# A change to a kernel

A Trainium2 kernel in Tile. Each change is traced through the code before it is run; then its result is given, and at the end why.

## The inputs

From the reference program:

~~~python
kernel_name = 'mk_seq_postln_d1_jaxref_r8_d99791'
_drawn_inputs = setup_inputs
def setup_inputs(seed: int=0):
    np.random.seed(seed)
    _w = jnp.asarray
    def _L0_attn_setup():
        import jax, jax.numpy as jnp
        import numpy as np
        D_MODEL = 128
        N_HEADS = 16
        HEAD_DIM = D_MODEL // N_HEADS
        SCALE = HEAD_DIM ** (-0.5)
        MIN_VAL = jnp.finfo(jnp.float32).min
        def _split_heads(y):
            B, T, _ = y.shape
            return y.reshape(B, T, N_HEADS, HEAD_DIM).transpose(0, 2, 1, 3)
        key = jax.random.key(seed)
        ks = jax.random.split(key, 7)
        B, T = (1, 256)
        s = D_MODEL ** (-0.5)
        return {'x': jax.random.normal(ks[0], (B, T, D_MODEL), dtype=jnp.float32), 'Wq': jax.random.normal(ks[1], (D_MODEL, D_MODEL), dtype=jnp.float32) * s, 'Wk1': jax.random.normal(ks[2], (D_MODEL, D_MODEL), dtype=jnp.float32) * s, 'Wk2': jax.random.normal(ks[3], (D_MODEL, D_MODEL), dtype=jnp.float32) * s, 'Wv': jax.random.normal(ks[4], (D_MODEL, D_MODEL), dtype=jnp.float32) * s, 'Wo': jax.random.normal(ks[5], (D_MODEL, D_MODEL), dtype=jnp.float32) * s, 'lambda_logit': jnp.zeros((N_HEADS,), dtype=jnp.float32)}
    _L0_attn_in = _L0_attn_setup()
    def _L0_ffn_setup():
        import jax, jax.numpy as jnp
        import numpy as np
        E = 8
        K = 2
        D = 128
        H = 4 * D
        EPS = 1e-05
        TEMP = 1.5
        key = jax.random.key(seed)
        ks = jax.random.split(key, 6)
        B, T = (2, 256)
        x = jax.random.normal(ks[0], (B, T, D), dtype=jnp.float32)
        gamma = jnp.ones((D,), dtype=jnp.float32)
        beta = jnp.zeros((D,), dtype=jnp.float32)
        router_w = jax.random.normal(ks[1], (E, D), dtype=jnp.float32) * 0.02
        W1 = jax.random.normal(ks[2], (E, D, H), dtype=jnp.float32) * 0.02
        W2 = jax.random.normal(ks[3], (E, H, D), dtype=jnp.float32) * 0.02
        return {'x': x, 'gamma': gamma, 'beta': beta, 'router_w': router_w, 'W1': W1, 'W2': W2}
    _L0_ffn_in = _L0_ffn_setup()
    _d = {'L0_attn_x': _L0_attn_in['x'], 'L0_attn_Wq': _L0_attn_in['Wq'], 'L0_attn_Wk1': _L0_attn_in['Wk1'], 'L0_attn_Wk2': _L0_attn_in['Wk2'], 'L0_attn_Wv': _L0_attn_in['Wv'], 'L0_attn_Wo': _L0_attn_in['Wo'], 'L0_attn_lambda_logit': _L0_attn_in['lambda_logit'], 'L0_ffn_gamma': _L0_ffn_in['gamma'], 'L0_ffn_beta': _L0_ffn_in['beta'], 'L0_ffn_router_w': _L0_ffn_in['router_w'], 'L0_ffn_W1': _L0_ffn_in['W1'], 'L0_ffn_W2': _L0_ffn_in['W2']}
    _x0 = _d['L0_attn_x']
    _d['L0_attn_x'] = jax.random.normal(jax.random.fold_in(jax.random.key(seed), 1), (8, 512, 128), dtype=_x0.dtype)
    del _x0
    return _d
def setup_inputs(seed=0):
    import zlib
    import numpy as np
    out = dict(_drawn_inputs(seed))
    spreads = {'L0_attn_lambda_logit': (0.0, 0.8), 'L0_ffn_gamma': (1.0, 0.6), 'L0_ffn_beta': (0.0, 0.8)}
    factors = {'L0_ffn_router_w': 8.0, 'L0_ffn_W1': 8.0, 'L0_ffn_W2': 8.0}
    for name, (base, spread) in spreads.items():
        noise = np.random.default_rng([zlib.crc32(name.encode()), seed]).standard_normal(out[name].shape)
        drawn = base * np.exp(spread * noise) if base else spread * noise
        out[name] = jnp.asarray(drawn.astype(out[name].dtype))
    for name, factor in factors.items():
        out[name] = (out[name] * factor).astype(out[name].dtype)
    return out
~~~

## The kernel

This version passes the check below.

~~~python
from collections import deque
from contextlib import ExitStack
import concourse.bass as bass
import concourse.tile as tile
from concourse import mybir
from concourse.masks import make_causal_mask, make_identity
from concourse._compat import with_exitstack
F32 = mybir.dt.float32
BF16 = mybir.dt.bfloat16
AF = mybir.ActivationFunctionType
ALU = mybir.AluOpType
AX = mybir.AxisListType
PSUM = bass.MemoryType.PSUM
@with_exitstack
def kernel_body(
    ctx: ExitStack,
    tc: tile.TileContext,
    x: bass.AP,
    wq: bass.AP,
    wk: bass.AP,
    wv: bass.AP,
    wo: bass.AP,
    lam: bass.AP,
    gamma: bass.AP,
    beta: bass.AP,
    rw: bass.AP,
    w1: bass.AP,
    w2: bass.AP,
    out: bass.AP,
):
    nc = tc.nc
    P = 128
    B, T, D = x.shape
    H = lam.shape[0]
    HD = D // H
    NP = H // 2
    NG = H // 4
    Q = 32
    NJ = T // Q
    JT = P // Q
    E, _, FF = w1.shape
    NT = T // P
    NB = B * NT
    NF = FF // P
    SCALE = float(HD) ** -0.5
    EPS = 1e-5
    TEMP = 1.5
    NEG = -1e30
    const = ctx.enter_context(tc.tile_pool(name="const", bufs=1))
    ident = const.tile([P, P], F32, name="ident")
    make_identity(nc, ident)
    identb = const.tile([P, P], BF16, name="identb")
    make_identity(nc, identb)
    maskb = const.tile([P, P], BF16, name="maskb")
    make_causal_mask(nc, maskb, NEG)
    nhalf = const.tile([P, NT], F32, name="nhalf")
    nc.gpsimd.memset(nhalf, -0.5)
    rank = const.tile([P, NT, E], F32, name="rank")
    for e in range(E):
        nc.gpsimd.memset(rank[:, :, e : e + 1], float(E - e))
    gam = const.tile([P, 1], F32, name="gam")
    bet = const.tile([P, 1], F32, name="bet")
    rw_sb = const.tile([P, E], F32, name="rw_sb")
    w1_sb = const.tile([P, E, FF], F32, name="w1_sb")
    w2_sb = const.tile([P, E, NF, D], F32, name="w2_sb")
    lg = const.tile([P, NB, E], F32, name="lg")
    wd = const.tile([P, NB, E], F32, name="wd")
    def rstd_of(pool, mv, n, tag):
        ve = pool.tile([P, n], F32, tag=f"{tag}_ve", name=f"{tag}_ve")
        nc.vector.tensor_scalar(ve, mv[:, :, 1], EPS, None, ALU.add)
        rs = pool.tile([P, n], F32, tag=f"{tag}_rs", name=f"{tag}_rs")
        nc.gpsimd.tensor_tensor(rs, ve, nhalf[:, :n], ALU.pow)
        return rs
    def stats_of(pool, src, mv, tag):
        st = pool.tile([P, 6], F32, tag=f"{tag}_st", name=f"{tag}_st")
        nc.vector.bn_stats(st, src)
        nc.vector.bn_aggr(mv, st)
    with ExitStack() as actx:
        aw = actx.enter_context(tc.tile_pool(name="aw", bufs=1))
        xp = actx.enter_context(tc.tile_pool(name="xp", bufs=2))
        qkp = actx.enter_context(tc.tile_pool(name="qkp", bufs=2))
        ep = actx.enter_context(tc.tile_pool(name="ep", bufs=3))
        ap_ = actx.enter_context(tc.tile_pool(name="ap", bufs=2))
        tp = actx.enter_context(tc.tile_pool(name="tp", bufs=2))
        op = actx.enter_context(tc.tile_pool(name="op", bufs=1))
        sp = actx.enter_context(tc.tile_pool(name="sp", bufs=4))
        bp = actx.enter_context(tc.tile_pool(name="bp", bufs=3))
        ps_s = actx.enter_context(tc.tile_pool(name="ps_s", bufs=2, space=PSUM))
        ps_t = actx.enter_context(tc.tile_pool(name="ps_t", bufs=1, space=PSUM))
        ps_o = actx.enter_context(tc.tile_pool(name="ps_o", bufs=1, space=PSUM))
        ps_m = actx.enter_context(tc.tile_pool(name="ps_m", bufs=2, space=PSUM))
        rp = actx.enter_context(tc.tile_pool(name="rp", bufs=2))
        hp = actx.enter_context(tc.tile_pool(name="hp", bufs=2))
        yp = actx.enter_context(tc.tile_pool(name="yp", bufs=2))
        stage = ep.tile([P, 2, NP, 128], F32, tag="et", name="stage")
        wqp = stage[:, 0].rearrange("p a (b c) -> p a b c", b=2)
        wkp = stage[:, 1].rearrange("p a (b s c) -> p a b s c", b=2, s=2)
        wq_sb = aw.tile([P, D], F32, name="wq_sb")
        wk_sb = aw.tile([P, 2, D], F32, name="wk_sb")
        wv_sb = aw.tile([P, D], F32, name="wv_sb")
        won = aw.tile([P, D], F32, name="won")
        wo_sb = aw.tile([P, 4, D], F32, name="wo_sb")
        nlam = aw.tile([P, NG], F32, name="nlam")
        hm = aw.tile([P, 4], F32, name="hm")
        hms = aw.tile([P, 4], F32, name="hms")
        hsel = aw.tile([P, 4, NG], F32, name="hsel")
        i4 = aw.tile([P, 4, Q], BF16, name="i4")
        mk = aw.tile([P, Q], BF16, name="mk")
        junk = aw.tile([P, T], F32, name="junk")
        xts = {}
        def load_x(b):
            xt = xp.tile([P, NT, D], F32, tag="xt", name=f"xt_{b}")
            nc.sync.dma_start(xt, x[b].rearrange("(c p) d -> p c d", p=P))
            xts[b] = xt
        load_x(0)
        nc.scalar.dma_start(wqp.rearrange("p a b c -> p a (b c)"), wq)
        nc.sync.dma_start(wkp.rearrange("p a b s c -> p a (b s c)"), wk)
        nc.scalar.dma_start(wv_sb, wv)
        for h in range(4):
            nc.scalar.dma_start(
                nlam[Q * h : Q * h + Q, :],
                lam.rearrange("(g h) -> h g", h=4)[h].partition_broadcast(Q),
            )
        for g in range(NG):
            nc.sync.dma_start(
                won[32 * g : 32 * g + 32, :],
                wo.rearrange("(j r) g e -> j r g e", r=32)[:, 0:HD, g, :],
            )
        nc.scalar.dma_start(gam, gamma.unsqueeze(1))
        nc.scalar.dma_start(bet, beta.unsqueeze(1))
        nc.scalar.dma_start(rw_sb, rw)
        nc.gpsimd.memset(hsel, 1.0)
        for low in (True, False):
            nc.gpsimd.affine_select(
                out=hsel,
                in_=hsel,
                pattern=[[-HD if low else HD, 4], [-32 if low else 32, NG]],
                compare_op=ALU.is_ge,
                fill=0.0,
                base=0 if low else HD - 1,
                channel_multiplier=1 if low else -1,
            )
        nc.vector.tensor_reduce(hm, hsel, AX.X, ALU.max)
        nc.vector.tensor_scalar_mul(hms, hm, SCALE)
        for g in range(NG):
            r = slice(32 * g, 32 * g + 32)
            nc.vector.tensor_copy(i4[r], identb[r, r].unsqueeze(1).to_broadcast([32, 4, Q]))
            nc.vector.tensor_copy(mk[r], maskb[r, r])
        nc.vector.tensor_copy(wq_sb.rearrange("p (a b d) -> p a b d", a=NP, b=2), wqp[:, :, :, 0:HD])
        for s in range(2):
            nc.vector.tensor_copy(
                wk_sb[:, s].rearrange("p (a b d) -> p a b d", a=NP, b=2), wkp[:, :, :, s, 0:HD]
            )
        nc.scalar.activation(nlam, nlam, AF.Sigmoid)
        nc.vector.tensor_scalar_mul(nlam, nlam, -1.0)
        for h in range(4):
            nc.vector.tensor_scalar_mul(wo_sb[:, h, :], won, hm[:, h : h + 1])
        qkv = {}
        kept = {}
        def kept_of(b):
            if b not in kept:
                kept[b] = (
                    rp.tile([P, NT, D], F32, tag="x1", name=f"x1_{b}"),
                    rp.tile([P, NT, P], F32, tag="xnT", name=f"xnT_{b}"),
                )
            return kept[b]
        def projection_tasks(b):
            xT = xp.tile([P, NT, P], F32, tag="xT", name=f"xT_{b}")
            qs = qkp.tile([P, T], F32, tag="qs", name=f"qs_{b}")
            qb = qkp.tile([P, NJ, 4, Q], F32, tag="qb", name=f"qb_{b}")
            kT = qkp.tile([P, 2, T], F32, tag="kT", name=f"kT_{b}")
            vt = qkp.tile([P, NT, D], F32, tag="vt", name=f"vt_{b}")
            qkv[b] = (qb, kT, vt)
            xTf = xT.rearrange("p c t -> p (c t)")
            def transpose_x():
                pm = ps_m.tile([P, NT, P], F32, tag="pm", name=f"pmx_{b}")
                for c in range(NT):
                    nc.tensor.transpose(pm[:, c, :], xts[b][:, c, :], ident)
                nc.vector.tensor_copy(xT, pm)
            def project_q():
                pm = ps_m.tile([P, T], F32, tag="pm", name=f"pmq_{b}")
                nc.tensor.matmul(pm, lhsT=wq_sb, rhs=xTf, start=True, stop=True)
                nc.vector.tensor_copy(qs, pm)
                for h in range(4):
                    nc.gpsimd.tensor_scalar(
                        qb[:, :, h, :],
                        qs.rearrange("p (j q) -> p j q", q=Q),
                        hms[:, h : h + 1],
                        1.0,
                        ALU.mult,
                        ALU.mult,
                    )
            def project_k(s):
                pm = ps_m.tile([P, T], F32, tag="pm", name=f"pmk_{b}_{s}")
                nc.tensor.matmul(pm, lhsT=wk_sb[:, s, :], rhs=xTf, start=True, stop=True)
                nc.scalar.copy(kT[:, s, :], pm)
            def project_v():
                pm = ps_m.tile([P, NT, D], F32, tag="pm", name=f"pmv_{b}")
                for c in range(NT):
                    nc.tensor.matmul(pm[:, c, :], lhsT=xT[:, c, :], rhs=wv_sb, start=True, stop=True)
                nc.vector.tensor_copy(vt, pm)
            return [transpose_x, project_q, lambda: project_k(0), lambda: project_k(1), project_v]
        class Unit:
            def __init__(self, b, j, blk):
                self.b, self.j, self.blk = b, j, blk
                self.L = (j + 1) * Q
                self.n = -(-self.L // P)
                self.i, self.jj = j // JT, j % JT
                self.early = self.L <= T // 2
                self.slots = [(gp, None) for gp in range(2)] if self.early else [
                    (gp, s) for gp in range(2) for s in range(2)
                ]
                self.pieces = [(0, 1), (2, 3)] if self.early else [(g,) for g in range(NG)]
                self.nm = sp.tile([P, NG, 2], F32, tag="nm", name=f"nm_{b}_{j}")
                self.et = ep.tile([P, NG, 2, T], F32, tag="et", name=f"et_{b}_{j}")
                self.at = self.aT = self.c2 = None
            def scores(self, slot):
                gp, s = slot
                qb, kT, _ = qkv[self.b]
                L, j = self.L, self.j
                sc = ps_s.tile([P, 2, T], F32, tag="sc", name=f"sc_{self.b}_{j}_{gp}_{s}")
                for si in range(2) if s is None else (s,):
                    lo = 0 if s is not None else si * (T // 2)
                    for gi in range(2):
                        r = slice(32 * (2 * gp + gi), 32 * (2 * gp + gi) + 32)
                        nc.tensor.matmul(
                            sc[:, gi, lo : lo + L],
                            lhsT=qb[r, j].rearrange("p h q -> p (h q)"),
                            rhs=kT[r, si, :L],
                            start=True,
                            stop=False,
                        )
                    for gi in range(2):
                        r = slice(32 * (2 * gp + gi), 32 * (2 * gp + gi) + 32)
                        nc.tensor.matmul(
                            sc[:, gi, lo + L - Q : lo + L],
                            lhsT=i4[r].rearrange("p h q -> p (h q)"),
                            rhs=mk[r],
                            start=False,
                            stop=True,
                        )
                return sc
            def maxima(self, slot, sc):
                gp, s = slot
                g = slice(2 * gp, 2 * gp + 2)
                if s is None:
                    nc.vector.tensor_reduce(
                        self.nm[:, g, :],
                        sc.rearrange("p g (s l) -> p g s l", s=2)[:, :, :, : self.L],
                        AX.X,
                        ALU.max,
                        negate=True,
                    )
                else:
                    nc.vector.tensor_reduce(
                        self.nm[:, g, s], sc[:, :, : self.L], AX.X, ALU.max, negate=True
                    )
            def exps(self, slot, sc):
                gp, s = slot
                for gi in range(2):
                    g = 2 * gp + gi
                    for si in range(2) if s is None else (s,):
                        lo = 0 if s is not None else si * (T // 2)
                        nc.scalar.activation(
                            self.et[:, g, si, : self.L],
                            sc[:, gi, lo : lo + self.L],
                            AF.Exp,
                            bias=self.nm[:, g, si : si + 1],
                            accum_out=self.blk["sums"][:, si, self.jj, g : g + 1],
                        )
            def ratios(self):
                sums, jj = self.blk["sums"], self.jj
                r2 = sp.tile([P, NG], F32, tag="r2", name=f"r2_{self.b}_{self.j}")
                nc.vector.reciprocal(r2, sums[:, 1, jj, :])
                c1 = sp.tile([P, NG], F32, tag="c1", name=f"c1_{self.b}_{self.j}")
                nc.vector.tensor_mul(c1, sums[:, 0, jj, :], nlam)
                self.c2 = sp.tile([P, NG], F32, tag="c2", name=f"c2_{self.b}_{self.j}")
                nc.vector.tensor_mul(self.c2, c1, r2)
            def combine(self, piece):
                if self.at is None:
                    self.ratios()
                    self.at = ap_.tile([P, NG, T], F32, tag="at", name=f"at_{self.b}_{self.j}")
                L = self.L
                for g in piece:
                    nc.vector.scalar_tensor_tensor(
                        self.at[:, g, :L],
                        self.et[:, g, 1, :L],
                        self.c2[:, g : g + 1],
                        self.et[:, g, 0, :L],
                        ALU.mult,
                        ALU.add,
                    )
                if piece[-1] == 1:
                    nc.vector.tensor_reduce(
                        self.blk["den"][:, self.jj, 0:2],
                        self.at[:, 0:2, :L],
                        AX.X,
                        ALU.add,
                        apply_absolute_value=True,
                    )
            def magnitudes(self, piece):
                for g in piece:
                    if g >= 2:
                        nc.scalar.activation(
                            junk[:, : self.L],
                            self.at[:, g, : self.L],
                            AF.Abs,
                            accum_out=self.blk["den"][:, self.jj, g : g + 1],
                        )
            def widths(self):
                return [min(P, self.L - P * kb) for kb in range(self.n)]
            def transposes(self, piece):
                pt = ps_t.tile([P, 4, P], F32, tag="pt", name=f"pt_{self.b}_{self.j}_{piece[0]}")
                for x_, g in enumerate(piece):
                    for kb, kw in enumerate(self.widths()):
                        nc.tensor.transpose(
                            pt[:kw, x_ * self.n + kb, :],
                            self.at[:, g, kb * P : kb * P + kw],
                            ident,
                        )
                return pt
            def evacuate(self, piece, pt):
                if self.aT is None:
                    self.aT = tp.tile(
                        [P, NG, NT, P], F32, tag="aT", name=f"aT_{self.b}_{self.j}"
                    )
                n, w = self.n, self.widths()
                g = slice(piece[0], piece[-1] + 1)
                src = pt[:, : len(piece) * n, :].rearrange("p (g n) q -> p g n q", n=n)
                full = n if w[-1] == P else n - 1
                if full:
                    nc.scalar.copy(self.aT[:, g, :full, :], src[:, :, :full, :])
                if full < n:
                    nc.scalar.copy(self.aT[: w[-1], g, full, :], src[: w[-1], :, full, :])
            def times_v(self):
                vt = qkv[self.b][2]
                if "po" not in self.blk:
                    self.blk["po"] = ps_o.tile([P, JT, P], F32, tag="po", name=f"po_{self.b}_{self.i}")
                for kb, kw in enumerate(self.widths()):
                    for g in range(NG):
                        nc.tensor.matmul(
                            self.blk["po"][32 * g : 32 * g + 32, self.jj, :],
                            lhsT=vt[:kw, kb, 32 * g : 32 * g + 32],
                            rhs=self.aT[:kw, g, kb, :],
                            start=(kb == 0),
                            stop=(kb == self.n - 1),
                        )
        def block_tasks(b, i, blk):
            n = b * NT + i
            s = {}
            x1, xnT = kept_of(b)
            def reciprocals():
                s["oraw"] = op.tile([P, JT, P], F32, tag="oraw", name=f"oraw_{n}")
                nc.scalar.copy(s["oraw"], blk["po"])
                dg = bp.tile([P, JT, NG], F32, tag="dg", name=f"dg_{n}")
                nc.vector.scalar_tensor_tensor(
                    dg, blk["sums"][:, 0], 1e-6, blk["den"], ALU.mult, ALU.max
                )
                rd = bp.tile([P, JT, NG], F32, tag="rd", name=f"rd_{n}")
                nc.vector.reciprocal(rd, dg)
                s["rexp"] = op.tile([P, JT, NG, 32], F32, tag="rexp", name=f"rexp_{n}")
                nc.gpsimd.tensor_copy(s["rexp"], rd.unsqueeze(3).to_broadcast([P, JT, NG, 32]))
            def normalise():
                pm = ps_m.tile([P, JT, P], F32, tag="pm", name=f"pmr_{n}")
                for jj in range(JT):
                    nc.tensor.transpose(
                        pm[:, jj, :], s["rexp"][:, jj].rearrange("p g r -> p (g r)"), ident
                    )
                s["on"] = op.tile([P, 4, JT, Q], F32, tag="on", name=f"on_{n}")
                nc.vector.tensor_mul(
                    s["on"].rearrange("p h j q -> p j h q"),
                    s["oraw"].rearrange("p j (h q) -> p j h q", q=Q),
                    pm.rearrange("p j (h q) -> p j h q", q=Q),
                )
            def project_out():
                pm = ps_m.tile([P, D], F32, tag="pm", name=f"pmo_{n}")
                for h in range(4):
                    nc.tensor.matmul(
                        pm,
                        lhsT=s["on"][:, h].rearrange("p j q -> p (j q)"),
                        rhs=wo_sb[:, h, :],
                        start=(h == 0),
                        stop=(h == 3),
                    )
                xa = bp.tile([P, D], F32, tag="xa", name=f"xa_{n}")
                nc.vector.tensor_add(xa, pm, xts[b][:, i, :])
                mv = bp.tile([P, 1, 2], F32, tag="mv1", name=f"mv1_{n}")
                stats_of(bp, xa, mv[:, 0, :], "l1")
                s["xa"], s["mv"], s["rs"] = xa, mv, rstd_of(bp, mv, 1, "l1")
            def first_norm():
                nc.vector.tensor_scalar(
                    x1[:, i, :], s["xa"], s["mv"][:, 0, 0:1], s["rs"], ALU.subtract, ALU.mult
                )
                mv = bp.tile([P, 1, 2], F32, tag="mv2", name=f"mv2_{n}")
                stats_of(bp, x1[:, i, :], mv[:, 0, :], "l2")
                s["mv2"], s["rs2"] = mv, rstd_of(bp, mv, 1, "l2")
            def second_norm():
                xh = bp.tile([P, D], F32, tag="xh", name=f"xh_{n}")
                nc.vector.tensor_scalar(
                    xh, x1[:, i, :], s["mv2"][:, 0, 0:1], s["rs2"], ALU.subtract, ALU.mult
                )
                pm = ps_m.tile([P, P], F32, tag="pm", name=f"pmn_{n}")
                nc.tensor.transpose(pm, xh, ident)
                nc.vector.tensor_scalar(xnT[:, i, :], pm, gam, bet, ALU.mult, ALU.add)
            def logits():
                pm = ps_m.tile([P, E], F32, tag="pm", name=f"pml_{n}")
                nc.tensor.matmul(pm, lhsT=xnT[:, i, :], rhs=rw_sb, start=True, stop=True)
                nc.vector.tensor_copy(lg[:, n, :], pm)
            return [reciprocals, normalise, project_out, first_norm, second_norm, logits]
        def router(n0, nn):
            sl = slice(n0, n0 + nn)
            shape = [P, nn, E]
            def small(tag):
                return bp.tile([P, NT], F32, tag=f"r_{tag}", name=f"r_{tag}_{n0}")[:, :nn]
            def wide(tag):
                return bp.tile([P, NT, E], F32, tag=f"r_{tag}", name=f"r_{tag}_{n0}")[:, :nn]
            def bc(t):
                return t.unsqueeze(2).to_broadcast(shape)
            def top(eq, tag):
                score, r, oh = wide(f"score{tag}"), small(f"rank{tag}"), wide(f"oh{tag}")
                nc.vector.tensor_mul(score, eq, rank[:, :nn])
                nc.vector.tensor_reduce(r, score, AX.X, ALU.max)
                nc.vector.tensor_tensor(oh, score, bc(r), ALU.is_equal)
                return oh
            m1, d1 = small("m1"), wide("d1")
            nc.vector.tensor_reduce(m1, lg[:, sl, :], AX.X, ALU.max)
            nc.vector.tensor_sub(d1, lg[:, sl, :], bc(m1))
            ex, sm, rc, pr = wide("ex"), small("sm"), small("rc"), wide("pr")
            nc.scalar.activation(ex, d1, AF.Exp, scale=1.0 / TEMP)
            nc.vector.tensor_reduce(sm, ex, AX.X, ALU.add)
            nc.vector.reciprocal(rc, sm)
            nc.vector.tensor_mul(pr, ex, bc(rc))
            eq1 = wide("eq1")
            nc.vector.tensor_single_scalar(eq1, d1, 0.0, ALU.is_equal)
            oh1 = top(eq1, "1")
            d2, m2, eq2 = wide("d2"), small("m2"), wide("eq2")
            nc.vector.scalar_tensor_tensor(d2, oh1, NEG, d1, ALU.mult, ALU.add)
            nc.vector.tensor_reduce(m2, d2, AX.X, ALU.max)
            nc.vector.tensor_tensor(eq2, d2, bc(m2), ALU.is_equal)
            oh2 = top(eq2, "2")
            both = wide("both")
            nc.vector.tensor_add(both, oh1, oh2)
            nc.vector.scalar_tensor_tensor(wd[:, sl, :], both, 0.5, pr, ALU.mult, ALU.mult)
        def expert_tasks(b, c0):
            CN = 2
            x1, xnT = kept_of(b)
            cs = slice(c0, c0 + CN)
            toks = xnT[:, cs, :].rearrange("p c t -> p (c t)")
            w = CN * P
            t = {}
            def hidden(e, half):
                if half == 0:
                    t["hT", e] = hp.tile([P, NF, w], F32, tag="hT", name=f"hT_{b}_{c0}_{e}")
                pz = ps_m.tile([P, NF // 2, w], F32, tag="pm", name=f"pz_{b}_{c0}_{e}_{half}")
                for k in range(NF // 2):
                    f = half * (NF // 2) + k
                    nc.tensor.matmul(
                        pz[:, k, :], lhsT=w1_sb[:, e, f * P : (f + 1) * P], rhs=toks, start=True, stop=True
                    )
                fs = slice(half * (NF // 2), (half + 1) * (NF // 2))
                th = hp.tile([P, NF // 2, w], F32, tag="th", name=f"th_{b}_{c0}_{e}_{half}")
                nc.scalar.activation(th, pz, AF.Tanh, scale=0.5)
                nc.vector.scalar_tensor_tensor(
                    t["hT", e][:, fs, :], th, 1.0, pz, ALU.add, ALU.mult
                )
            def outputs(e):
                if e == 0:
                    t["acc"] = yp.tile([P, CN, D], F32, tag="acc", name=f"acc_{b}_{c0}")
                    nc.gpsimd.tensor_scalar(t["acc"], x1[:, cs, :], 2.0, None, ALU.mult)
                acc, hT = t["acc"], t["hT", e]
                py = ps_m.tile([P, CN, D], F32, tag="pm", name=f"py_{b}_{c0}_{e}")
                for c in range(CN):
                    for f in range(NF):
                        nc.tensor.matmul(
                            py[:, c, :],
                            lhsT=hT[:, f, c * P : (c + 1) * P],
                            rhs=w2_sb[:, e, f, :],
                            start=(f == 0),
                            stop=(f == NF - 1),
                        )
                for c in range(CN):
                    n = b * NT + c0 + c
                    nc.vector.scalar_tensor_tensor(
                        acc[:, c, :], py[:, c, :], wd[:, n, e : e + 1], acc[:, c, :], ALU.mult, ALU.add
                    )
            def last_norm():
                acc = t["acc"]
                mv = yp.tile([P, CN, 2], F32, tag="mv3", name=f"mv3_{b}_{c0}")
                for c in range(CN):
                    stats_of(yp, acc[:, c, :], mv[:, c, :], "l3")
                t["mv"], t["rs"] = mv, rstd_of(yp, mv, CN, "l3")
            def store():
                ot = yp.tile([P, CN, D], F32, tag="ot", name=f"ot_{b}_{c0}")
                for c in range(CN):
                    nc.vector.tensor_scalar(
                        ot[:, c, :],
                        t["acc"][:, c, :],
                        t["mv"][:, c, 0:1],
                        t["rs"][:, c : c + 1],
                        ALU.subtract,
                        ALU.mult,
                    )
                nc.sync.dma_start(out[b].rearrange("(c p) d -> p c d", p=P)[:, cs, :], ot)
            tasks = [lambda: hidden(0, 0), lambda: hidden(0, 1)]
            for e in range(E):
                if e + 1 < E:
                    tasks.append(lambda e=e: hidden(e + 1, 0))
                    tasks.append(lambda e=e: hidden(e + 1, 1))
                tasks.append(lambda e=e: outputs(e))
            return tasks + [last_norm, store]
        for task in projection_tasks(0):
            task()
        misc, experts = deque(), deque()
        to_combine, to_transpose, to_evacuate, to_multiply = deque(), deque(), deque(), deque()
        def route(b, c0, cn):
            router(b * NT + c0, cn)
            for c in range(c0, c0 + cn, 2):
                experts.extend(expert_tasks(b, c))
        def after_blocks(u):
            u.times_v()
            if u.jj == JT - 1:
                tasks = block_tasks(u.b, u.i, u.blk)
                tasks[0]()
                misc.extend(tasks[1:])
                if u.i == NT - 1 or (u.b == B - 1 and u.i == 1):
                    c0 = 2 if u.b == B - 1 and u.i == NT - 1 else 0
                    misc.append(lambda: route(u.b, c0, u.i + 1 - c0))
        steps = 2 * (3 * E + 2) / (2 * NG * Q * NJ * (NJ + 1) / 2)
        due = 0.0
        def round_of(u=None, slot=None, left=1):
            nonlocal due
            sc = u.scores(slot) if u else None
            for _ in range(len(to_multiply)):
                after_blocks(to_multiply.popleft())
            for _ in range(len(to_evacuate)):
                v, piece, pt = to_evacuate.popleft()
                v.evacuate(piece, pt)
                v.magnitudes(piece)
                if piece[-1] == NG - 1:
                    to_multiply.append(v)
            for _ in range(len(to_transpose)):
                v, piece = to_transpose.popleft()
                to_evacuate.append((v, piece, v.transposes(piece)))
            if u:
                u.maxima(slot, sc)
            for _ in range(-(-len(to_combine) // left)):
                v, piece = to_combine.popleft()
                v.combine(piece)
                to_transpose.append((v, piece))
            if u:
                u.exps(slot, sc)
            if misc:
                misc.popleft()()
            if u:
                width = 2 * u.L * (2 if slot[1] is None else 1)
                due += width * steps * (1.15 if u.b < B - 1 else 1.6)
            else:
                due += 2
            while due >= 1 and experts:
                experts.popleft()()
                due -= 1
            due = min(due, 2.0)
        with tc.manual_schedule(
            engines={mybir.EngineType.PE, mybir.EngineType.DVE, mybir.EngineType.Activation}
        ):
            for b in range(B):
                if b == 0:
                    for e in range(E):
                        nc.sync.dma_start(w1_sb[:, e, :], w1[e])
                        nc.sync.dma_start(w2_sb[:, e], w2[e].rearrange("(c p) d -> p c d", p=P))
                for j in range(NJ):
                    if j % JT == 0:
                        blk = {
                            "sums": bp.tile([P, 2, JT, NG], F32, tag="sums", name=f"sums_{b}_{j}"),
                            "den": bp.tile([P, JT, NG], F32, tag="den", name=f"den_{b}_{j}"),
                        }
                    if b + 1 < B and j == 6:
                        load_x(b + 1)
                    if b + 1 < B and j == 8:
                        misc.extend(projection_tasks(b + 1))
                    u = Unit(b, j, blk)
                    for k, slot in enumerate(u.slots):
                        round_of(u, slot, len(u.slots) - k)
                    to_combine.extend((u, piece) for piece in u.pieces)
            while to_combine or to_transpose or to_evacuate or to_multiply or misc or experts:
                round_of(left=2)
def kernel(**inputs):
    import numpy as _np
    import concourse.bacc as _bacc
    import concourse.tile as _tile
    from concourse import mybir as _mybir
    from concourse.bass_utils import run_bass_kernel_spmd as _run
    a = {k: _np.asarray(v) for k, v in inputs.items()}
    x = a["L0_attn_x"]
    B, T, D = x.shape
    H = a["L0_attn_lambda_logit"].shape[0]
    HD = D // H
    def columns(first, second):
        w = _np.zeros((D, H // 2, 2, 2, 32), x.dtype)
        for s, m in enumerate((first, second)):
            w[:, :, :, s, :HD] = m.T.reshape(D, H // 2, 2, HD)
        return w.reshape(D, H // 2, 128)
    wo = _np.zeros((4, 32, H // 4, D), x.dtype)
    wo[:, :HD] = a["L0_attn_Wo"].T.reshape(H // 4, 4, HD, D).transpose(1, 2, 0, 3)
    arrays = {
        "x": x,
        "wq": columns(a["L0_attn_Wq"], a["L0_attn_Wq"]),
        "wk": columns(a["L0_attn_Wk1"], a["L0_attn_Wk2"]),
        "wv": a["L0_attn_Wv"].T,
        "wo": wo.reshape(128, H // 4, D),
        "lam": a["L0_attn_lambda_logit"],
        "gamma": a["L0_ffn_gamma"],
        "beta": a["L0_ffn_beta"],
        "rw": a["L0_ffn_router_w"].T,
        "w1": a["L0_ffn_W1"],
        "w2": a["L0_ffn_W2"],
    }
    arrays = {f"in_{k}_dram": _np.ascontiguousarray(v) for k, v in arrays.items()}
    nc = _bacc.Bacc("TRN2", target_bir_lowering=False, num_devices=1)
    args = [
        nc.dram_tensor(k, v.shape, _mybir.dt.from_np(v.dtype), kind="ExternalInput").ap()
        for k, v in arrays.items()
    ]
    args.append(nc.dram_tensor("out_0_dram", (B, T, D), _mybir.dt.float32, kind="ExternalOutput").ap())
    with _tile.TileContext(nc) as tc:
        kernel_body(tc, *args)
    r = _run(nc, [arrays], core_ids=[0])
    return r.results[0]["out_0_dram"]
~~~

## The check

Each version is built for the chip and then run in the instruction-level simulator with its race detector on. The run must end, and the outputs must be finite and agree with the reference within bounds. A version can fail by a data race, a semaphore race, a deadlock, NaN or inf, wrong values, a read of memory that it has not written, or a refusal by the build. The simulator fills memory that was never written with NaN and refuses most reads of bytes that still belong to an earlier tile. Tile gives a tile its slot at its first write; tiles of one tag take their slots in the order in which the code first writes them, while other ready work may be reordered; a deadlock over slots is found when the kernel is built.

## Change 1, to the kernel above

~~~diff
--- before.py
+++ after.py
@@ -176,29 +176,31 @@
                 pm = ps_m.tile([P, NT, P], F32, tag="pm", name=f"pmx_{b}")
                 for c in range(NT):
                     nc.tensor.transpose(pm[:, c, :], xts[b][:, c, :], ident)
-                nc.vector.tensor_copy(xT, pm)
+                on_dve.append(lambda: nc.vector.tensor_copy(xT, pm))
             def project_q():
                 pm = ps_m.tile([P, T], F32, tag="pm", name=f"pmq_{b}")
                 nc.tensor.matmul(pm, lhsT=wq_sb, rhs=xTf, start=True, stop=True)
-                nc.vector.tensor_copy(qs, pm)
-                for h in range(4):
-                    nc.gpsimd.tensor_scalar(
-                        qb[:, :, h, :],
-                        qs.rearrange("p (j q) -> p j q", q=Q),
-                        hms[:, h : h + 1],
-                        1.0,
-                        ALU.mult,
-                        ALU.mult,
-                    )
+                def spread():
+                    nc.vector.tensor_copy(qs, pm)
+                    for h in range(4):
+                        nc.gpsimd.tensor_scalar(
+                            qb[:, :, h, :],
+                            qs.rearrange("p (j q) -> p j q", q=Q),
+                            hms[:, h : h + 1],
+                            1.0,
+                            ALU.mult,
+                            ALU.mult,
+                        )
+                on_dve.append(spread)
             def project_k(s):
                 pm = ps_m.tile([P, T], F32, tag="pm", name=f"pmk_{b}_{s}")
                 nc.tensor.matmul(pm, lhsT=wk_sb[:, s, :], rhs=xTf, start=True, stop=True)
-                nc.scalar.copy(kT[:, s, :], pm)
+                on_act.append(lambda: nc.scalar.copy(kT[:, s, :], pm))
             def project_v():
                 pm = ps_m.tile([P, NT, D], F32, tag="pm", name=f"pmv_{b}")
                 for c in range(NT):
                     nc.tensor.matmul(pm[:, c, :], lhsT=xT[:, c, :], rhs=wv_sb, start=True, stop=True)
-                nc.vector.tensor_copy(vt, pm)
+                on_dve.append(lambda: nc.vector.tensor_copy(vt, pm))
             return [transpose_x, project_q, lambda: project_k(0), lambda: project_k(1), project_v]
         class Unit:
             def __init__(self, b, j, blk):
@@ -367,10 +369,12 @@
                         pm[:, jj, :], s["rexp"][:, jj].rearrange("p g r -> p (g r)"), ident
                     )
                 s["on"] = op.tile([P, 4, JT, Q], F32, tag="on", name=f"on_{n}")
-                nc.vector.tensor_mul(
-                    s["on"].rearrange("p h j q -> p j h q"),
-                    s["oraw"].rearrange("p j (h q) -> p j h q", q=Q),
-                    pm.rearrange("p j (h q) -> p j h q", q=Q),
+                on_dve.append(
+                    lambda: nc.vector.tensor_mul(
+                        s["on"].rearrange("p h j q -> p j h q"),
+                        s["oraw"].rearrange("p j (h q) -> p j h q", q=Q),
+                        pm.rearrange("p j (h q) -> p j h q", q=Q),
+                    )
                 )
             def project_out():
                 pm = ps_m.tile([P, D], F32, tag="pm", name=f"pmo_{n}")
@@ -382,31 +386,40 @@
                         start=(h == 0),
                         stop=(h == 3),
                     )
-                xa = bp.tile([P, D], F32, tag="xa", name=f"xa_{n}")
-                nc.vector.tensor_add(xa, pm, xts[b][:, i, :])
-                mv = bp.tile([P, 1, 2], F32, tag="mv1", name=f"mv1_{n}")
-                stats_of(bp, xa, mv[:, 0, :], "l1")
-                s["xa"], s["mv"], s["rs"] = xa, mv, rstd_of(bp, mv, 1, "l1")
+                def residual():
+                    xa = bp.tile([P, D], F32, tag="xa", name=f"xa_{n}")
+                    nc.vector.tensor_add(xa, pm, xts[b][:, i, :])
+                    mv = bp.tile([P, 1, 2], F32, tag="mv1", name=f"mv1_{n}")
+                    stats_of(bp, xa, mv[:, 0, :], "l1")
+                    s["xa"], s["mv"], s["rs"] = xa, mv, rstd_of(bp, mv, 1, "l1")
+                on_dve.append(residual)
             def first_norm():
-                nc.vector.tensor_scalar(
-                    x1[:, i, :], s["xa"], s["mv"][:, 0, 0:1], s["rs"], ALU.subtract, ALU.mult
+                def norm():
+                    nc.vector.tensor_scalar(
+                        x1[:, i, :], s["xa"], s["mv"][:, 0, 0:1], s["rs"], ALU.subtract, ALU.mult
+                    )
+                    mv = bp.tile([P, 1, 2], F32, tag="mv2", name=f"mv2_{n}")
+                    stats_of(bp, x1[:, i, :], mv[:, 0, :], "l2")
+                    s["mv2"], s["rs2"] = mv, rstd_of(bp, mv, 1, "l2")
+                on_dve.append(norm)
+            def second_norm():
+                def norm():
+                    s["xh"] = bp.tile([P, D], F32, tag="xh", name=f"xh_{n}")
+                    nc.vector.tensor_scalar(
+                        s["xh"], x1[:, i, :], s["mv2"][:, 0, 0:1], s["rs2"], ALU.subtract, ALU.mult
+                    )
+                on_dve.append(norm)
+            def turn():
+                pm = ps_m.tile([P, P], F32, tag="pm", name=f"pmn_{n}")
+                nc.tensor.transpose(pm, s["xh"], ident)
+                on_dve.append(
+                    lambda: nc.vector.tensor_scalar(xnT[:, i, :], pm, gam, bet, ALU.mult, ALU.add)
                 )
-                mv = bp.tile([P, 1, 2], F32, tag="mv2", name=f"mv2_{n}")
-                stats_of(bp, x1[:, i, :], mv[:, 0, :], "l2")
-                s["mv2"], s["rs2"] = mv, rstd_of(bp, mv, 1, "l2")
-            def second_norm():
-                xh = bp.tile([P, D], F32, tag="xh", name=f"xh_{n}")
-                nc.vector.tensor_scalar(
-                    xh, x1[:, i, :], s["mv2"][:, 0, 0:1], s["rs2"], ALU.subtract, ALU.mult
-                )
-                pm = ps_m.tile([P, P], F32, tag="pm", name=f"pmn_{n}")
-                nc.tensor.transpose(pm, xh, ident)
-                nc.vector.tensor_scalar(xnT[:, i, :], pm, gam, bet, ALU.mult, ALU.add)
             def logits():
                 pm = ps_m.tile([P, E], F32, tag="pm", name=f"pml_{n}")
                 nc.tensor.matmul(pm, lhsT=xnT[:, i, :], rhs=rw_sb, start=True, stop=True)
-                nc.vector.tensor_copy(lg[:, n, :], pm)
-            return [reciprocals, normalise, project_out, first_norm, second_norm, logits]
+                on_dve.append(lambda: nc.vector.tensor_copy(lg[:, n, :], pm))
+            return [reciprocals, normalise, project_out, first_norm, second_norm, turn, logits]
         def router(n0, nn):
             sl = slice(n0, n0 + nn)
             shape = [P, nn, E]
@@ -459,9 +472,11 @@
                     )
                 fs = slice(half * (NF // 2), (half + 1) * (NF // 2))
                 th = hp.tile([P, NF // 2, w], F32, tag="th", name=f"th_{b}_{c0}_{e}_{half}")
-                nc.scalar.activation(th, pz, AF.Tanh, scale=0.5)
-                nc.vector.scalar_tensor_tensor(
-                    t["hT", e][:, fs, :], th, 1.0, pz, ALU.add, ALU.mult
+                on_act.append(lambda: nc.scalar.activation(th, pz, AF.Tanh, scale=0.5))
+                on_dve_late.append(
+                    lambda: nc.vector.scalar_tensor_tensor(
+                        t["hT", e][:, fs, :], th, 1.0, pz, ALU.add, ALU.mult
+                    )
                 )
             def outputs(e):
                 if e == 0:
@@ -478,18 +493,24 @@
                             start=(f == 0),
                             stop=(f == NF - 1),
                         )
-                for c in range(CN):
-                    n = b * NT + c0 + c
-                    nc.vector.scalar_tensor_tensor(
-                        acc[:, c, :], py[:, c, :], wd[:, n, e : e + 1], acc[:, c, :], ALU.mult, ALU.add
-                    )
+                def weigh():
+                    for c in range(CN):
+                        n = b * NT + c0 + c
+                        nc.vector.scalar_tensor_tensor(
+                            acc[:, c, :], py[:, c, :], wd[:, n, e : e + 1], acc[:, c, :], ALU.mult, ALU.add
+                        )
+                on_dve.append(weigh)
             def last_norm():
+                on_dve.append(last_stats)
+            def last_stats():
                 acc = t["acc"]
                 mv = yp.tile([P, CN, 2], F32, tag="mv3", name=f"mv3_{b}_{c0}")
                 for c in range(CN):
                     stats_of(yp, acc[:, c, :], mv[:, c, :], "l3")
                 t["mv"], t["rs"] = mv, rstd_of(yp, mv, CN, "l3")
             def store():
+                on_dve.append(last_scale)
+            def last_scale():
                 ot = yp.tile([P, CN, D], F32, tag="ot", name=f"ot_{b}_{c0}")
                 for c in range(CN):
                     nc.vector.tensor_scalar(
@@ -508,8 +529,16 @@
                     tasks.append(lambda e=e: hidden(e + 1, 1))
                 tasks.append(lambda e=e: outputs(e))
             return tasks + [last_norm, store]
+        on_act, on_dve, on_dve_late = [], [], []
+        def run(steps):
+            now = list(steps)
+            steps.clear()
+            for step in now:
+                step()
         for task in projection_tasks(0):
             task()
+            run(on_dve)
+            run(on_act)
         misc, experts = deque(), deque()
         to_combine, to_transpose, to_evacuate, to_multiply = deque(), deque(), deque(), deque()
         def route(b, c0, cn):
@@ -527,47 +556,54 @@
                     misc.append(lambda: route(u.b, c0, u.i + 1 - c0))
         steps = 2 * (3 * E + 2) / (2 * NG * Q * NJ * (NJ + 1) / 2)
         due = 0.0
-        def round_of(u=None, slot=None, left=1):
+        def round_of(now=None, ahead=None):
             nonlocal due
-            sc = u.scores(slot) if u else None
             for _ in range(len(to_multiply)):
                 after_blocks(to_multiply.popleft())
+            if ahead:
+                ahead["sc"] = ahead["u"].scores(ahead["slot"])
             for _ in range(len(to_evacuate)):
                 v, piece, pt = to_evacuate.popleft()
                 v.evacuate(piece, pt)
                 v.magnitudes(piece)
                 if piece[-1] == NG - 1:
                     to_multiply.append(v)
+            run(on_act)
+            if now:
+                now["u"].maxima(now["slot"], now["sc"])
             for _ in range(len(to_transpose)):
                 v, piece = to_transpose.popleft()
                 to_evacuate.append((v, piece, v.transposes(piece)))
-            if u:
-                u.maxima(slot, sc)
+            run(on_dve)
+            left = now["left"] if now else 2
             for _ in range(-(-len(to_combine) // left)):
                 v, piece = to_combine.popleft()
                 v.combine(piece)
                 to_transpose.append((v, piece))
-            if u:
-                u.exps(slot, sc)
+            if now:
+                now["u"].exps(now["slot"], now["sc"])
+                if now["left"] == 1:
+                    to_combine.extend((now["u"], piece) for piece in now["u"].pieces)
+            run(on_dve_late)
             if misc:
                 misc.popleft()()
-            if u:
-                width = 2 * u.L * (2 if slot[1] is None else 1)
-                due += width * steps * (1.15 if u.b < B - 1 else 1.6)
+            if now:
+                width = 2 * now["u"].L * (2 if now["slot"][1] is None else 1)
+                due += width * steps * (1.15 if now["u"].b < B - 1 else 1.6)
             else:
-                due += 2
-            while due >= 1 and experts:
+                due += 1
+            if due >= 1 and experts:
                 experts.popleft()()
                 due -= 1
             due = min(due, 2.0)
         with tc.manual_schedule(
             engines={mybir.EngineType.PE, mybir.EngineType.DVE, mybir.EngineType.Activation}
         ):
+            for e in range(E):
+                nc.sync.dma_start(w1_sb[:, e, :], w1[e])
+                nc.sync.dma_start(w2_sb[:, e], w2[e].rearrange("(c p) d -> p c d", p=P))
+            last = None
             for b in range(B):
-                if b == 0:
-                    for e in range(E):
-                        nc.sync.dma_start(w1_sb[:, e, :], w1[e])
-                        nc.sync.dma_start(w2_sb[:, e], w2[e].rearrange("(c p) d -> p c d", p=P))
                 for j in range(NJ):
                     if j % JT == 0:
                         blk = {
@@ -580,10 +616,18 @@
                         misc.extend(projection_tasks(b + 1))
                     u = Unit(b, j, blk)
                     for k, slot in enumerate(u.slots):
-                        round_of(u, slot, len(u.slots) - k)
-                    to_combine.extend((u, piece) for piece in u.pieces)
-            while to_combine or to_transpose or to_evacuate or to_multiply or misc or experts:
-                round_of(left=2)
+                        ahead = {"u": u, "slot": slot, "left": len(u.slots) - k}
+                        if last is None:
+                            ahead["sc"] = u.scores(slot)
+                        else:
+                            round_of(last, ahead)
+                        last = ahead
+            round_of(last)
+            while (
+                to_combine or to_transpose or to_evacuate or to_multiply
+                or misc or experts or on_act or on_dve or on_dve_late
+            ):
+                round_of()
 def kernel(**inputs):
     import numpy as _np
     import concourse.bacc as _bacc
~~~

### Trace

1. Hunks in order.
- Projection tasks: PSUM evacuations of `xT`, `qs`/`qb`, `kT`, `vt` deferred to `on_dve`/`on_act`; tag `pm`.
- `normalise`, `project_out`, `first_norm`, `second_norm`: DVE parts deferred; new task `turn` holds the transpose; `logits` defers the copy into `lg`.
- `hidden`: Tanh to `on_act`, the `hT` product to `on_dve_late`; `outputs` defers `weigh`; `last_norm` and `store` deferred.
- New lists and `run`; batch 0 projections flushed after each task.
- `round_of(now, ahead)`: scores issued one round early (tag `sc`, 2 slots); at most one expert task per round.
- Driver: weight DMAs hoisted; `Unit` built one slot ahead; tail loop also drains the three lists.

2. Deferred writes against first reads. A task is popped at the end of round r. Its closures run in round r+1 at `run(on_act)`, `run(on_dve)`, `run(on_dve_late)`, all above the pops of r+1. So every chain (`xT` to `project_q`, `s["on"]` to `project_out`, `s["xh"]` to `turn`, `xnT` to `logits`, `lg` to `route`, `hT` to `outputs`) has the write traced before the read. `th` is written at `on_act`, read at `on_dve_late`. `last_norm` appends after `weigh` has already run. Closed by the position of the three `run` lines.

3. Tag `pm`, 2 slots, one bank each. A round first-writes at most one misc tile and one expert tile. Their readers sit in round r+1 before the pops, so round r+1's tiles reuse slots whose readers are already earlier in program order. `if due >= 1 and experts` keeps the count at two. PE after those writes waits on earlier DVE/ACT work, save where two `pt` tiles are written in one round.

4. Tag `sc`, 2 slots. Round r writes `ahead["sc"]` while `now["sc"]` is live. The third tile needs the slot of the previous round's `now`, whose `exps` ended that round. PSUM stays 4+1+1+2 = 8 banks.

5. Attention pipeline timing. Let R be the round where unit u has `now["left"] == 1`; its pieces enter `to_combine` after the combine loop, so combining starts at R+1, as before. Late units, left 4,3,2,1 with 4 pieces: ceil(4/4), ceil(3/3), ceil(2/2), 1, one piece per round. Each piece: combine r, transpose r+1, evacuate r+2. `pt` (1 slot): evacuation of the previous tile is traced at the top of the round, before the transposes.

6. Unequal neighbours. Unit j=7 (2 pieces) before j=8 (left 4): one, one, none. Unit j=15 (4 pieces) before j=0 of the next batch (left 2): ceil(4/2)=2 pieces in one round. Next round writes pt_A then pt_B with one slot; pt_B waits on the ACT evacuation of pt_A in the following round. Does ACT reach it? ACT first runs `exps` of the current round, which need `maxima` and `now["sc"]`; those scores were issued a round earlier, before pt_B. The evacuation then needs only pt_A.

7. What else does ACT meet before that evacuation? In round r: `exps`, then misc ACT work. `route` issues an Exp that depends on DVE ops traced in round r after `run(on_dve_late)`; those DVE closures read `pm` tiles written in round r-1, before pt_B. In r+1, `after_blocks` comes first: `times_v` on PE, behind pt_B, and if `jj == 3`, `reciprocals` puts `nc.scalar.copy(s["oraw"], blk["po"])` on ACT ahead of the evacuation. That would be a cycle, so the rounds are counted.

8. Let R be j=15's last round. R+1 (now j0, left 2): combine g0,g1. R+2 (left 1): transposes g0,g1, combine g2,g3. R+3: evacuate g0,g1, transposes g2,g3, combine one of j0's pieces. R+4: evacuate g2,g3, `to_multiply`. R+5: `times_v` j15. Unit j14: combined R-3..R, last evacuated R+2, `times_v` at R+3, between pt_B's write (R+2) and pt_A's evacuation. j14 has jj=2, so no ACT copy. At R+4 `to_multiply` is empty. No cycle there.

9. DVE side of the same rounds. Does ACT's evacuation at R+3 depend on DVE? `evacuate` g0 writes `aT` of j15 (tag `aT`, 2 slots: j13, j14); it needs j13's slot, read by `times_v` at R-1. In R+3, evacuate g0, then g1 waits on pt_B, which waited on evacuate g0. PE then runs R+2's misc/expert matmuls needing `pm` slots freed by R+2's closures. In R+4: evacuate g2, pt g3, evacuate g3. The `aT` of j0 is first written at R+5 (combine R+3, transpose R+4), needing j14's slot, freed at R+3. At R+4 the j0 transpose waits on evacuate g3, earlier on ACT. Consistent.

10. Tag `at`, 2 slots: j0's `at` written R+3 needs j14's, last read by `magnitudes` at R+2. Tag `et`, 3 slots, written in `exps`: j1's at R+3 needs j14's, combined by R. `nm` has 4 slots. `sums`/`den`, 3 slots: block readers come at most a block later.

11. `po`, 1 slot: `reciprocals` copies it straight after the last `times_v`. `oraw`, `rexp`, `on` have 1 slot: the next block's `reciprocals` needs `normalise`'s deferred multiply traced earlier. Blocks 0 and 1 are 8 rounds apart. `misc` now holds 6 tasks per block. Block 3 ends at R+5: tasks pop R+5..R+10, `route` R+11. Block 0 of the next batch: j3 ends R+8, combine R+9,R+10, evacuate R+12, `reciprocals` R+13. Its tasks pop R+13..R+18; block 1 (j7 ends R+16, combine R+17,R+18) at R+21. Projections are queued near R+16, behind block 0, ahead of block 1: R+19..R+23. `normalise` of block 1 pops at R+24, long before block 2 near R+39.

12. Expert pace. 52 tasks per batch, rounds per batch 8·2+8·4 = 48, and now at most one task per round, fewer in early rounds: `steps` = 52/(2·4·32·136) = 0.001494; j0 width 128 gives 0.22 with 1.15. Early j adds 0.22(j+1) per round, late 0.11(j+1) ≥ 0.99. Per batch: j0..j3 total 4.4, j4..j7 and late at most 8+32, so about 44 to 46 tasks against 52. The old `while` could drain 60. The backlog grows by about 7 per batch.

13. Does the backlog collide with `rp` (2 slots)? Experts of batch b read `x1_b`, `xnT_b`; they are queued at round 11 of batch b+1. `x1_{b+2}` is first written by `norm` of block 0: `first_norm` pops R+15, runs R+16 of batch b+2, `xnT` at R+18. From round 11 of b+1 to round 16 of b+2 there are 53 rounds, supplying one batch's worth (about 45) plus rounds 11..16 (about 6): about 51 for b=0. `x1_0` is last read by `outputs(0)` of the second group, task 31. `xnT_0` is last read by `hidden(7,1)`, task 26+22 = 48, by round 18: met for b=0.

14. For b=1 the backlog adds about 7: task 100 must pop by round 18 of batch 3; supply from round 11 of batch 1 is about 2·45+8 = 98. For b=2, task 152 against about 143; the gap widens. Then the DVE write `xnT[:, i, :]` of batch b+2 waits for a slot whose last PE reader is traced later, behind `logits`' matmul reading that same `xnT`, and behind DVE-released `pm` slots. With `manual_schedule` on PE, DVE and ACT, this is a cycle.

15. Weighing. Reads are all preceded by writes and PSUM tags close. The one-task cap lets expert work fall behind until the `xnT` slot cannot be released, by batch 3 or 4 on any schedule. The forecast is a slot deadlock found at build.

Verdict before the run: it deadlocks (chance of passing: 7 in 100).

### Result

The version deadlocked.

~~~text
DeadlockException: Deadlock detected!
Tile xt_5_7510 (needed by I-7511, InstDMACopy from kernel.py::113) is waiting for a slot of tag 'xt' of pool 'xp' (bufs=2); all of that tag's slots are held by xt_3_3836, xt_4_5673.
Tile acc_2_2_7300 (needed by I-7301, InstTensorScalarPtr from kernel.py::484) is waiting for a slot of tag 'acc' of pool 'yp' (bufs=2); all of that tag's slots are held by acc_1_2_5117, acc_2_0_6296.
Tile xnT_3_5712 (needed by I-5978, InstTensorScalarPtr from kernel.py::416) is waiting for a slot of tag 'xnT' of pool 'rp' (bufs=2); all of that tag's slots are held by xnT_1_2040, xnT_2_3875.
If the tiles on a line above must be live at the same time, raise bufs= for their tag or give some of them another tag.
  line 669, in kernel: with _tile.TileContext(nc) as tc:
~~~

## Trying a fix

Steps 12 to 14 found this: `if due >= 1 and experts` pops at most 48 tasks per batch against 52. As step 14 says for b=1, xnT_3 waits while xnT_1 still has readers. The `xt` and `acc` lines are likely consequences. A repair can restore pace without crowding `pm`.

~~~diff
--- before.py
+++ after.py
@@ -593,7 +593,11 @@
             else:
                 due += 1
-            if due >= 1 and experts:
+            while due >= 1 and experts:
                 experts.popleft()()
                 due -= 1
+                if due >= 1 and experts:
+                    run(on_act)
+                    run(on_dve)
+                    run(on_dve_late)
             due = min(due, 2.0)
         with tc.manual_schedule(
~~~

Supply returns to about 60 tasks per batch against 52. Before each extra task the lists are flushed, so both `pm` readers precede the third tile. The risk is a flushed Tanh behind the second `pt` write at R+2 or R+3. There `due` starts below 1 whenever experts wait and gains at most 0.61, or 1 in the tail, so no second task pops. Passing is likely. Chance of passing: 86 in 100.

The patched version passed the check.

The pass confirms that restoring the drain rate lifts the slot deadlock; the patched version was not run on a chip. That the `xt` and `acc` waits were consequences is borne out, as both went without a line of their own. The patch cures the fault. It gives up part of the deferral in rounds with an extra expert task. Keeping the cap and leaving only `last_norm` and `store` out of the count would not restore the pace: 48 counted tasks per batch would remain against 46 pops.

## Why change 1 failed

Tile's slot rule decides it, together with the code: `manual_schedule` fixes the PE and DVE order, and under `bufs=2` the first write of `xnT_3` waits for the last reader of `xnT_1`. That reader, the matmuls of task 100, was traced on PE behind the `logits` matmul, which reads `xnT_3`, so neither could go first. Task 100 was due before round 18 of batch 3, after only 38+46+15 = 99 pops (hand count). Before the change, `while due >= 1 and experts` kept the pace.

On a chip. The build stops while the instructions are being ordered, so no program exists and nothing reaches a chip.

The trace in hindsight. Steps 12 to 14 decided it.

Three estimates were off. Step 12, "grows by about 7 per batch": 46 tasks pop, so it grows by 6. Step 14, "about 2·45+8 = 98": the count before the write is 38+46+15 = 99, short by one task. Step 14, "about 143": the count is 38+92+15 = 145.

Step 15 left "batch 3 or 4" open; the message settles it as batch 3. The patched version, which changes only how many tasks a round may pop and flushes between them, passed.

To carry over. When a change caps how fast a deferred task queue drains under a fixed engine order, count pops per batch against tasks queued, over several batches. For each tag those tasks read, check that the last reader is traced before the first write of the tile `bufs` places later, or, where it is traced after it, that nothing it depends on or queues behind needs that write. The two `pt` tiles of step 6 are such a harmless case.
